# A change to a kernel

A Trainium2 kernel in raw Bass. Each change is traced through the code before it is run; then its result is given, and at the end why.

## The inputs

From the reference program:

~~~python
kernel_name = 'mk_flamingo_gated_d1_seqx_r4_439fe1'
~~~

The reference program's inputs, by name, type and shape:

~~~text
x: float32 [8, 256, 512]
ctx_2048: float32 [8, 256, 512]
g_xattn: float32 [1]
g_ffn: float32 [1]
L0_xattn_Wq: float32 [1024, 512]
L0_xattn_Wk: float32 [512, 128]
L0_xattn_Wv: float32 [512, 128]
L0_xattn_Wsk: float32 [512, 128]
L0_xattn_Wsv: float32 [512, 128]
L0_xattn_Wo: float32 [512, 512]
L0_ffn_w_router: float32 [512, 128]
L0_ffn_w_gate: float32 [512, 2048]
L0_ffn_w_up: float32 [512, 2048]
L0_ffn_w_down: float32 [256, 512]
L0_ffn_amplitudes: float32 [128, 8, 2]
L0_ffn_expert_scale: float32 [128]
L0_ffn_shared_w_gate: float32 [512, 512]
L0_ffn_shared_w_up: float32 [512, 512]
L0_ffn_shared_w_down: float32 [512, 512]
~~~

## The kernel

This version passes the check below. Parts that the changes do not touch are left out, as marked.

~~~python
from contextlib import ExitStack
import numpy as np
import concourse.bass as bass
from concourse import mybir
ALU = mybir.AluOpType
ACT = mybir.ActivationFunctionType
AX = mybir.AxisListType
F32 = mybir.dt.float32
F32R = mybir.dt.float32r
P = 128
B, T, HID = 8, 256, 512
H, HK = 32, 8
G = H // HK
D = HID // H
W = 64
NB = T // W
HC = HID // P
TB = T // P
NT = B * TB
# ... lines 20 to 25 stand in the diff
FS = 512
FFN_EPS = 1e-8
NG = 4
GT = B * T // NG
def wait_alone(eng, sem, value, passed):
    eng.wait_ge(sem, value)
    eng.sem_inc(passed, 1)
def newton_rsqrt(dve, done, count, var_eps, root, rstd, tmp):
    def link(ins):
        count[0] += 1
        ins.then_inc(done, 1)
        dve.wait_ge(done, count[0])
    link(dve.reciprocal(rstd, root))
    link(dve.tensor_tensor(tmp, rstd, rstd, ALU.mult))
    link(dve.tensor_tensor(tmp, tmp, var_eps, ALU.mult))
    link(dve.tensor_scalar(tmp, tmp, -0.5, 1.5, ALU.mult, ALU.add))
    link(dve.tensor_tensor(rstd, rstd, tmp, ALU.mult))
def build_attention(nc, ctx, a, X, ident, x1_stats):
    def sb(name, shape, dt=F32):
        return ctx.enter_context(nc.sbuf_tensor(name, shape, dt))
    def ps(name, shape):
        return ctx.enter_context(nc.psum_tensor(name, shape, F32))
    def sem(name):
        return ctx.enter_context(nc.semaphore(name))
    WQ = {h: sb(f"wq_{h}", [P, 2 * HC, HID], F32R) for h in ("hi", "lo")}
    WKV = {h: sb(f"wkv_{h}", [P, 4, HC, P], F32R) for h in ("hi", "lo")}
    WO = {h: sb(f"wo_{h}", [P, HC, HID], F32R) for h in ("hi", "lo")}
    ctx_rows = sb("ctx_rows", [P, TB, HID])
    xn = sb("xn", [P, TB, HID])
    AT = {h: sb(f"actT_{h}", [P, 2 * HC, T], F32R) for h in ("hi", "lo")}
    Q = {h: sb(f"qT_{h}", [P, 2, NB, 2, W], F32R) for h in ("hi", "lo")}
    K = {h: sb(f"kT_{h}", [P, NB, 2, W], F32R) for h in ("hi", "lo")}
    KM = {h: sb(f"kmask_{h}", [P, 2, NB * 2 * W], F32R) for h in ("hi", "lo")}
    VT = sb("vT", [P, NB, 2, W])
    VA = sb("v_ones", [P, NB, HK, 2 * D])
    bias = sb("bias", [P, HK * 2, 4 * W])
    SC = sb("scores_sb", [P, RING, 2, 4 * W])
    NM = sb("neg_max", [P, RING, 2])
    PT = sb("probsT", [P, 2, 2 * NB, G, W])
    OS = sb("oT_sums", [P, T])
    RI = sb("inv_sums", [P, TB, G])
    O = sb("o_rows", [P, TB, HID])
    OT = {h: sb(f"oT_{h}", [P, TB, HC, P], F32R) for h in ("hi", "lo")}
    stage = PT[:, :, :, :, :].rearrange("p b h r q -> p (b h r q)").rearrange("p (s n) -> p s n", s=4)
    rel_pen = SC[:, 0, :, :]
    head_rows = sb("head_rows", [P, HK])
    slopes = sb("slopes", [P, 2 * HK])
    stats = sb("stats", [P, NT, 6])
    mv = sb("mean_var", [P, NT, 2])
    var_eps = sb("var_eps", [P, NT])
# ... lines 76 to 93 stand in the diff
    v_turned, v_ready, km_ready = sem("v_turned"), sem("v_ready"), sem("km_ready")
    scores_mm, sc_done, exp_done, probs_t = sem("scores_mm"), sem("sc_done"), sem("exp_done"), sem("probs_t")
# ... lines 96 to 103 stand in the diff
    wo_d = a["L0_xattn_Wo"].rearrange("(c p) n -> p c n", p=P)
    kv_d = [a[f"L0_xattn_{n}"].rearrange("(c p) n -> p c n", p=P) for n in ("Wsk", "Wk", "Wsv", "Wv")]
    def q_order(part, c):
        return part[:, c, :].rearrange("p (r g d) -> p g r d", r=G, g=HK)
    halves = []
    for c in range(2 * HC):
        halves.append((wq_d[:, c, :], {h: q_order(WQ[h], c) for h in WQ}, ("g r d", dict(g=HK, r=G))))
    for m in range(4):
        halves.append((kv_d[m], {h: WKV[h][:, m] for h in WKV}, ("c n", dict(c=HC))))
    for c in range(HC):
        halves.append((wo_d[:, c, :], {h: WO[h][:, c, :] for h in WO}, None))
    def raw(n):
        v = stage[:, (n // 2) % 4, (n % 2) * HID:(n % 2 + 1) * HID]
        shape = halves[n][2]
        return v.rearrange(f"p ({shape[0]}) -> p {shape[0]}", **shape[1]) if shape else v
    def probs_out(eng, nce, b, u):
        g, i = divmod(u, NB)
        if i < 2 and g >= 2:
            eng.wait_ge(pv_mm, b * HK + g - 1)
        eng.wait_ge(probs_t, b * UNITS + u + 1)
        first = 1 if i == 0 else 0
        dst = PT[:, g % 2, 2 * i + first:2 * i + 2].rearrange("p h r q -> p (h r q)")
        src = PX[:, u % 2, first:2].rearrange("p h k q -> p (h k q)")
        if u % 2 == 0:
# ... lines 128 to 159 stand in the diff
                    pool.wait_ge(proj_lo, b * 5 + 5)
                if g >= 2:
                    pool.wait_ge(scores_mm, b * UNITS + NB * (g - 1))
                for h in ("hi", "lo"):
# ... lines 164 to 221 stand in the diff
        def link(ins):
# ... lines 223 to 330 stand in the diff
        def turn_probs(b, u):
            g, i = divmod(u, NB)
            pe.wait_ge(exp_done, b * 2 * UNITS + 2 * u + 2)
            if u >= 2:
                pe.wait_ge(pt_done[u % 2], b * UNITS // 2 + u // 2)
            first = 1 if i == 0 else 0
            for h in range(first, 2):
                for pp in range(2):
                    ins = pe.transpose(PX[:, u % 2, h, pp, :], SC[:, u % RING, pp, (h - first) * P:(h - first + 1) * P],
                                       ident[:])
            ins.then_inc(probs_t, 1)
        def times_v(b, g):
            if g == 0:
                pe.wait_ge(v_ready, b + 1)
# ... lines 345 to 351 stand in the diff
                    ins = pe.matmul(PO[32 * r:32 * r + 2 * D, j * W:j * W + n], VA[:, j, g, :],
                                    PT[:, g % 2, 2 * j + 1:2 * j + 1 + n // W, r, :],
                                    start=j == 0, stop=j == NB - 1, skip_group_check=True)
# ... lines 355 to 416 stand in the diff
    def ps(name, shape):
        return ctx.enter_context(nc.psum_tensor(name, shape, F32))
    def sem(name):
        return ctx.enter_context(nc.semaphore(name))
    TOK = B * T
    XT = {h: sb(f"xnT_{h}", [P, HC, TOK], F32R) for h in ("hi", "lo")}
    big = sb("big", [P, 4, TOK])
    hT = big[:, :, :]
    mixed, cB = big[:, 0:2, :], big[:, 2, :]
    WB = {h: sb(f"w_{h}", [P, 2, 2, 4 * P], F32R) for h in ("hi", "lo")}
    raw = sb("w_raw", [P, 2, 2, 4 * P])
    DL = {h: sb(f"down_{h}", [P, 2, 4, P], F32R) for h in ("hi", "lo")}
    PR_ = sb("probs", [P, NT, E + 4])
    left = sb("probs_left", [P, NT * (E + 4)])
    probs_left = left[:, :].rearrange("p (t e) -> p t e", t=NT)
    coeffT = left[:, 0:TOK]
    SG = sb("silu_gate", [P, 2, GT])
    BS = sb("basis", [P, 2, GT])
    xn, logitsT = BS, SG
    MR = sb("mix_column", [P, P])
    amp = sb("amp", [P, KB, 2])
    amp2 = sb("amp2", [P, KB])
    mix = sb("mix", [P, KB])
    escale = sb("escale", [P, 1])
    col = {n: sb(n, [P, 1]) for n in ("mix_sum", "gate_f", "tanh_gate_f")}
    mv = sb("mean_var1", [P, NT, 2])
    ln = {n: sb(n, [P, NT]) for n in ("var_eps1", "root1", "rstd1", "tmp1")}
    top8 = sb("top8", [P, NT, 8])
    per_tile = {n: sb(n, [P, NT]) for n in ("row_max", "row_sum", "row_inv", "top_sum", "top_inv")}
    PT = ps("ps_turn", [P, 2, GT])
    PG = ps("ps_gate", [P, 2, GT])
    PU = ps("ps_up", [P, 2, GT])
    consts_in, chain, root_done, tg_done = sem("f_consts"), sem("f_chain"), sem("f_root"), sem("f_tg")
    ve_done, ready = sem("f_var"), sem("f_ready")
    raw_in = [sem("raw_in0"), sem("raw_in1")]
    w_hi, w_lo = sem("w_hi_done"), sem("w_lo_done")
    xn_ready, xn_t, xT_hi, xT_lo = sem("f_xn"), sem("f_xnT"), sem("f_xT_hi"), sem("f_xT_lo")
    router_mm, logits_out, logits_t, logits_in = sem("router_mm"), sem("logits_out"), sem("logits_t"), sem("logits_in")
    shifted, exp_done, coeff_done, coeff_t, coeff_out = (
        sem("shifted"), sem("f_exp"), sem("coeff_done"), sem("coeff_t"), sem("coeff_out"))
    gate_mm, up_mm, silu_done, prod_done, basis_done, acc_done = (
        sem("gate_mm"), sem("up_mm"), sem("silu_done"), sem("prod_done"), sem("basis_done"), sem("acc_done"))
    mr_ready, cb_mm, cb_out = sem("mr_ready"), sem("cb_mm"), sem("cb_out")
    sd_hi, sd_lo, sd_mm, sd_out = sem("sd_hi"), sem("sd_lo"), sem("sd_mm"), sem("sd_out")
    d_hi, d_lo, d_mm, d_out, stored = sem("d_hi"), sem("d_lo"), sem("d_mm"), sem("d_out"), sem("stored")
# ... lines 462 to 469 left out
    def _(sp):
        for dst, src in ((amp[:], a["L0_ffn_amplitudes"]), (escale[:], a["L0_ffn_expert_scale"].rearrange("(e o) -> e o", o=1)),
                         (col["gate_f"][:], a["g_ffn"].partition_broadcast(P))):
            sp.dma_start(dst, src).then_inc(consts_in, 16)
        def load(idx, slot, first, second):
            if not isinstance(idx, int) or idx >= 2:
                sp.wait_ge(w_lo, (idx - 1) * 2)
            sp.dma_start(raw[:, slot, 0, :].rearrange("p (c n) -> p c n", c=first.shape[1])
                         if first.shape[1] * first.shape[2] == 4 * P else
                         raw[:, slot, 0, 0:2 * P].rearrange("p (c n) -> p c n", c=2), first).then_inc(raw_in[slot], 16)
            sp.dma_start(raw[:, slot, 1, :].rearrange("p (c n) -> p c n", c=second.shape[1])
                         if second.shape[1] * second.shape[2] == 4 * P else
                         raw[:, slot, 0, 2 * P:4 * P].rearrange("p (c n) -> p c n", c=2), second).then_inc(raw_in[slot], 16)
# ... lines 483 to 496 left out
        with sp.Fori(0, NT) as t:
            sp.wait_ge(d_out, t + 1)
            sp.dma_start(out_t[:, bass.ds(t, 1)], X[:, bass.ds(t, 1), :]).then_inc(stored, 16)
        sp.wait_ge(stored, 16 * NT)
# ... lines 501 to 503 left out
    def _(pool):
        pool.memset(PR_[:, :, E:E + 4], -5.0).then_inc(ready, 1)
        def split_lo(idx, slot, width=4 * P):
            pool.wait_ge(w_hi, idx * 2 + 2)
            for half in range(2):
                h, lo = (half, 0) if width == 4 * P else (0, half * width)
                where = (slice(None), slot, h, slice(lo, lo + width))
                pool.tensor_tensor(WB["lo"][where], raw[where], WB["hi"][where].bitcast(F32),
                                   ALU.subtract).then_inc(w_lo, 1)
# ... lines 513 to 515 left out
        pool.wait_ge(sd_hi, NT)
        pool.wait_ge(sd_lo, NT)
        pool.memset(mixed, 0.0).then_inc(ready, 1)
        pool.wait_ge(ready, 2)
        def add_up(e, i):
            for t in range(NG):
                pool.wait_ge(basis_done, e * NG + t + 1)
                dst = mixed[:, i, t * GT:(t + 1) * GT]
                pool.tensor_tensor(dst, dst, BS[:, t % 2, :], ALU.add).then_inc(acc_done, 1)
# ... lines 525 to 529 left out
    def _(act):
        def split_hi(idx, slot, used=None, width=4 * P):
            act.wait_ge(raw_in[slot], (idx - slot) * 16 + 32)
            if used:
                act.wait_ge(*used)
            for half in range(2):
                h, lo = (half, 0) if width == 4 * P else (0, half * width)
                where = (slice(None), slot, h, slice(lo, lo + width))
                act.activation(WB["hi"][where], raw[where], ACT.Copy).then_inc(w_hi, 1)
        act.wait_ge(consts_in, 48)
        act.activation(col["tanh_gate_f"][:], col["gate_f"][:], ACT.Tanh).then_inc(tg_done, 1)
        split_hi(0, 0, width=2 * P)
        split_hi(1, 1)
        act.wait_ge(ve_done, 1)
        act.activation(ln["root1"][:], ln["var_eps1"][:], ACT.Sqrt).then_inc(root_done, 1)
        with act.Fori(0, NT // 2) as p:
            for s in range(2):
                act.wait_ge(xn_t, p * 2 + s + 1)
                act.activation(at_tile(XT["hi"], p * 2 + s), PT[:, s, :].rearrange("p (c n) -> p c n", c=HC),
                               ACT.Copy).then_inc(xT_hi, 1)
# ... lines 550 to 575 left out
            act.activation(DL["hi"][:, s, 0:chunks, :], at_tile(src, t), ACT.Copy).then_inc(done, 1)
# ... lines 577 to 614 left out
    def _(dve):
        count = [0]
        def link(ins):
            count[0] += 1
            ins.then_inc(chain, 1)
            dve.wait_ge(chain, count[0])
# ... lines 621 to 634 left out
        with dve.Fori(0, NT // 2) as p:
            for s in range(2):
                one = bass.ds(p * 2 + s, 1)
# ... lines 638 to 641 left out
                dve.tensor_tensor(at_tile(XT["lo"], p * 2 + s), PT[:, s, :].rearrange("p (c n) -> p c n", c=HC),
                                  at_tile(XT["hi"], p * 2 + s).bitcast(F32), ALU.subtract).then_inc(xT_lo, 1)
# ... lines 644 to 693 left out
            dve.tensor_tensor(DL["lo"][:, s, 0:chunks, :], at_tile(src, t), DL["hi"][:, s, 0:chunks, :].bitcast(F32),
                              ALU.subtract).then_inc(lo, 1)
        def add_rows(mm, done, t, s):
            row = X[:, bass.ds(t, 1), :].rearrange("p o d -> p (o d)")
# ... lines 698 to 736 left out
    def _(pe):
# ... lines 738 to 743 left out
        def proj(out, stat, mov, chunks):
            n = [(c, s, m) for c in range(chunks) for s, m in PASSES]
            for j, (c, s, m) in enumerate(n):
                ins = pe.matmul(out, stat(s, c), mov(m, c), start=j == 0, stop=j == len(n) - 1)
            return ins
# ... lines 749 to 831 left out
def build(nc, a, out):
    with ExitStack() as whole:
        X = whole.enter_context(nc.sbuf_tensor("x_rows", [P, NT, HID], F32))
        ident = whole.enter_context(nc.sbuf_tensor("ident", [P, P], F32))
        x1_stats = whole.enter_context(nc.sbuf_tensor("x1_stats", [P, NT, 6], F32))
# ... lines 837 to 866 left out
~~~

## The check

Each version is built for the chip and then run in the instruction-level simulator with its race detector on. The run must end, and the outputs must be finite and agree with the reference within bounds. A version can fail by a data race, a semaphore race, a deadlock, NaN or inf, wrong values, a read of memory that it has not written, or a refusal by the build. The simulator fills memory that was never written with NaN and refuses most reads of bytes that still belong to an earlier tile.

## Change 1, to the kernel above

~~~diff
--- before.py
+++ after.py
@@ -20,6 +20,7 @@
 UNITS = HK * NB
 RING = 4
 LN_EPS = 1e-5
+BANKS = 3
 MASKED = -3.0e38
 PASSES = (("hi", "hi"), ("lo", "hi"), ("hi", "lo"))
 E, TOPK, KB, FI = 128, 4, 8, 256
@@ -76,18 +77,17 @@
     root = sb("root", [P, NT])
     rstd = sb("rstd", [P, NT])
     tmp = sb("tmp", [P, NT])
-    eps = sb("eps", [P, 1])
     gate = sb("gate", [P, 1])
     tg = sb("tanh_gate", [P, 1])
     PJ = ps("ps_proj", [P, 2, HID])
-    PS = ps("ps_scores", [P, 2, 2, 4 * W])
+    PS = ps("ps_scores", [P, BANKS, 2, 4 * W])
     PX = ps("ps_probsT", [P, 2, 2, 2, P])
-    PO = ps("ps_oT", [P, HID])
-    PN = ps("ps_o", [P, HID])
-    consts_in, weights_in, x_in, ctx_in = sem("consts_in"), sem("weights_in"), sem("x_in"), sem("ctx_in")
-    stage_in = [sem(f"stage_in{s}") for s in range(4)]
-    weights_hi, weights_lo, chain, root_done, tg_done = (
-        sem("weights_hi"), sem("weights_lo"), sem("chain"), sem("root_done"), sem("tg_done"))
+    PON = ps("ps_o", [P, 2, T])
+    PO, PN = PON[:, 0, :], PON[:, 1, :]
+    consts_in, ident_in, x_in, ctx_in = sem("consts_in"), sem("ident_in"), [sem(f"x_in{n}") for n in range(B)], sem("ctx_in")
+    stage_in = [sem(f"stage_in{n}") for n in range(8)]
+    weights_hi, chain, root_done, tg_done = sem("weights_hi"), sem("chain"), sem("root_done"), sem("tg_done")
+    weights_lo = [sem("weights_lo_pool"), sem("weights_lo_dve")]
     pool_ready, dve_passed = sem("pool_ready"), sem("dve_passed")
     xn_ready, prep_t, prep_hi, prep_lo = sem("xn_ready"), sem("prep_t"), sem("prep_hi"), sem("prep_lo")
     proj_mm, proj_hi, proj_lo = sem("proj_mm"), sem("proj_hi"), sem("proj_lo")
@@ -96,8 +96,8 @@
     pt_done = [sem("pt_done_act"), sem("pt_done_dve")]
     pv_mm, oT_out, o_turned, inv_done, o_done = (
         sem("pv_mm"), sem("oT_out"), sem("o_turned"), sem("inv_done"), sem("o_done"))
-    oT_mm, oT_hi, oT_lo, wo_mm, x1_done, st_done = (
-        sem("oT_mm"), sem("oT_hi"), sem("oT_lo"), sem("wo_mm"), sem("x1_done"), sem("st_done"))
+    oT_mm, oT_hi, oT_lo, wo_mm, x1_done, ve_done = (
+        sem("oT_mm"), sem("oT_hi"), sem("oT_lo"), sem("wo_mm"), sem("x1_done"), sem("ve_done"))
     x_t = a["x"].rearrange("b (t p) d -> p b t d", p=P)
     ctx_t = a["ctx_2048"].rearrange("b (t p) d -> p b t d", p=P)
     wq_d = a["L0_xattn_Wq"].rearrange("(c p) n -> p c n", p=P)
@@ -128,32 +128,49 @@
             nce.activation(dst, src, ACT.Copy).then_inc(pt_done[0], 1)
         else:
             nce.tensor_copy(dst, src).then_inc(pt_done[1], 1)
+    def wait_split(eng, n):
+        eng.wait_ge(weights_lo[n % 2], n // 2 + 1)
+    def split_lo(eng, n):
+        eng.wait_ge(weights_hi, n + 1)
+        eng.tensor_tensor(halves[n][1]["lo"], raw(n), halves[n][1]["hi"].bitcast(F32),
+                          ALU.subtract).then_inc(weights_lo[n % 2], 1)
+    def tile_columns(i):
+        src, t = i // TB, i % TB
+        return slice(None), slice(src * HC, (src + 1) * HC), slice(t * P, (t + 1) * P)
+    def row(view, n):
+        return view[:, bass.ds(n, 1), :].rearrange("p o d -> p (o d)")
+    TURN, OUT = 2, 3
+    PV, PV_OUT, TURN_O, NORM = 7, 8, 9, 10
+    PREP = [6, 10, 14, 18]
     block = ctx.enter_context(nc.Block())
     @block.sync
     def _(sp):
-        sp.dma_start(X[:, 0:TB, :], x_t[:, 0]).then_inc(x_in, 16)
         sp.dma_start(ctx_rows[:], ctx_t[:, 0]).then_inc(ctx_in, 16)
-        for dst, src in ((ident[:], a["identity"]), (head_rows[:], a["head_rows"]), (slopes[:], a["slopes"]),
-                         (rel_pen, a["rel_pen"]), (gate[:], a["g_xattn"].partition_broadcast(P))):
-            sp.dma_start(dst, src).then_inc(consts_in, 16)
+        sp.dma_start(ident[:], a["identity"]).then_inc(ident_in, 16)
+        sp.dma_start(X[:, 0:TB, :], x_t[:, 0]).then_inc(x_in[0], 16)
         for n in range(len(halves)):
             if n >= 8:
-                sp.wait_ge(weights_lo, n - 8 + 2 - n % 2)
+                wait_split(sp, n - 8)
             src = halves[n][0]
             dst = stage[:, (n // 2) % 4, (n % 2) * HID:(n % 2 + 1) * HID]
             if len(src.shape) == 3:
                 dst = dst.rearrange("p (c n) -> p c n", c=HC)
-            sp.dma_start(dst, src).then_inc(stage_in[(n // 2) % 4], 16)
-            if n < B - 1:
-                sp.dma_start(X[:, TB * (n + 1):TB * (n + 2), :], x_t[:, n + 1]).then_inc(x_in, 16)
+            sp.dma_start(dst, src).then_inc(stage_in[n % 8], 16)
+            if n == 7:
+                for dst, src in ((head_rows[:], a["head_rows"]), (slopes[:], a["slopes"]), (rel_pen, a["rel_pen"]),
+                                 (gate[:], a["g_xattn"].partition_broadcast(P))):
+                    sp.dma_start(dst, src).then_inc(consts_in, 16)
+        for n in range(1, B):
+            sp.dma_start(X[:, TB * n:TB * (n + 1), :], x_t[:, n]).then_inc(x_in[n], 16)
         with sp.Fori(0, B - 1) as b:
             sp.wait_ge(prep_t, b * 4 + 2)
             sp.dma_start(ctx_rows[:], ctx_t[:, bass.ds(b + 1, 1)].rearrange("p b t d -> p (b t) d")).then_inc(ctx_in, 16)
     @block.gpsimd
     def _(pool):
         pool.memset(VA[:], 1.0).then_inc(pool_ready, 1)
-        pool.memset(eps[:], LN_EPS).then_inc(pool_ready, 1)
-        pool.wait_ge(consts_in, 80)
+        for n in range(0, len(halves), 2):
+            split_lo(pool, n)
+        pool.wait_ge(consts_in, 64)
         with pool.Fori(0, B) as b:
             for g in range(HK):
                 if g == 0:
@@ -164,58 +181,103 @@
                     pool.tensor_tensor(KM[h][:, g % 2, :], K[h][:].bitcast(F32).rearrange("p j s w -> p (j s w)"),
                                        head_rows[:, g:g + 1].broadcast_to([P, NB * 2 * W]),
                                        ALU.mult).then_inc(km_ready, 1)
+    def probs_out(eng, nce, b, u):
+        g, i = divmod(u, NB)
+        if i < 2 and g >= 2:
+            eng.wait_ge(pv_mm, b * HK + g - 1)
+        eng.wait_ge(probs_t, b * UNITS + u + 1)
+        first = 1 if i == 0 else 0
+        dst = PT[:, g % 2, 2 * i + first:2 * i + 2].rearrange("p h r q -> p (h r q)")
+        src = PX[:, u % 2, first:2].rearrange("p h k q -> p (h k q)")
+        if u % 2 == 0:
+            nce.activation(dst, src, ACT.Copy).then_inc(pt_done[0], 1)
+        else:
+            nce.tensor_copy(dst, src).then_inc(pt_done[1], 1)
     @block.scalar
     def _(act):
-        act.wait_ge(pool_ready, 2)
-        act.wait_ge(consts_in, 80)
+        def split_hi(n):
+            act.wait_ge(stage_in[n % 8], 16 * (n // 8) + 16)
+            act.activation(halves[n][1]["hi"], raw(n), ACT.Copy).then_inc(weights_hi, 1)
+        def prep(b, i):
+            act.wait_ge(prep_t, b * 4 + i + 1)
+            act.activation(AT["hi"][tile_columns(i)], PJ[:, i % 2, :].rearrange("p (c n) -> p c n", c=HC),
+                           ACT.Copy).then_inc(prep_hi, 1)
+        def proj_out(b, n):
+            act.wait_ge(proj_mm, b * 6 + n + 1)
+            if n < 4:
+                act.activation(Q["hi"][:, n // 2, :, n % 2, :],
+                               PJ[:, n % 2, 0:T].rearrange("p (i w) -> p i w", i=NB), ACT.Copy).then_inc(proj_hi, 1)
+            else:
+                dst = K["hi"] if n == 4 else VT
+                act.activation(dst[:].rearrange("p j s w -> p s j w"),
+                               PJ[:, n % 2, :].rearrange("p (s j w) -> p s j w", s=2, j=NB),
+                               ACT.Copy).then_inc(proj_hi, 1)
+        def exps(b, s):
+            n = 2 * W if s % NB == 0 else 4 * W
+            for pp in range(2):
+                act.wait_ge(sc_done, b * 2 * UNITS + 2 * s + pp + 1)
+                act.activation(SC[:, s % RING, pp, 0:n], SC[:, s % RING, pp, 0:n], ACT.Exp,
+                               bias=NM[:, s % RING, pp:pp + 1], scale=-1.0).then_inc(exp_done, 1)
+        def pv_out(b, g):
+            act.wait_ge(pv_mm, b * HK + g + 1)
+            if g >= 1:
+                act.wait_ge(o_turned, b * HK + g)
+            act.activation(OS[:], PO, ACT.Copy).then_inc(oT_out, 1)
+        def oT_high(b, t):
+            act.wait_ge(oT_mm, b * TB + t + 1)
+            act.activation(OT["hi"][:, t], PX[:, t].rearrange("p h k n -> p (h k) n"), ACT.Copy).then_inc(oT_hi, 1)
+        def boundary(b, before, after):
+            if before:
+                pv_out(b - 1, HK - 2)
+                probs_out(act, nc.scalar, b - 1, UNITS - 2)
+            if after:
+                proj_out(b, 0)
+                proj_out(b, 1)
+            if before:
+                pv_out(b - 1, HK - 1)
+            if after:
+                proj_out(b, 2)
+                proj_out(b, 3)
+            if before:
+                for t in range(TB):
+                    oT_high(b - 1, t)
+            if after:
+                proj_out(b, 4)
+                proj_out(b, 5)
+        def units(b, last):
+            for s in range(UNITS):
+                exps(b, s)
+                if s >= OUT and (s - OUT) % 2 == 0:
+                    probs_out(act, nc.scalar, b, s - OUT)
+                g, r = divmod(s - PV_OUT, NB)
+                if r == 0 and g >= 0:
+                    pv_out(b, g)
+                if not last and s - 1 in PREP:
+                    prep(b + 1, PREP.index(s - 1))
+        act.wait_ge(ve_done, 1)
+        act.activation(root[:, 0:TB], var_eps[:, 0:TB], ACT.Sqrt).then_inc(root_done, 1)
+        prep(0, 0)
+        prep(0, 1)
+        for n in range(4):
+            split_hi(n)
+        prep(0, 2)
+        prep(0, 3)
+        for n in range(4, 12):
+            split_hi(n)
+        act.wait_ge(ve_done, 2)
+        act.activation(root[:, TB:NT], var_eps[:, TB:NT], ACT.Sqrt).then_inc(root_done, 1)
+        boundary(0, False, True)
+        for n in range(12, len(halves)):
+            split_hi(n)
+        act.wait_ge(consts_in, 64)
         act.activation(tg[:], gate[:], ACT.Tanh).then_inc(tg_done, 1)
-        def split_hi(n):
-            act.wait_ge(stage_in[(n // 2) % 4], 32 * (n // 8) + 32)
-            for_part = halves[n][1]["hi"]
-            act.activation(for_part, raw(n), ACT.Copy).then_inc(weights_hi, 1)
-        for n in range(8):
-            split_hi(n)
-        act.wait_ge(st_done, 1)
-        act.activation(root[:], var_eps[:], ACT.Sqrt).then_inc(root_done, 1)
-        for n in range(8, len(halves)):
-            split_hi(n)
-        with act.Fori(0, B) as b:
-            for i in range(4):
-                act.wait_ge(prep_t, b * 4 + i + 1)
-                src, t = i // 2, i % 2
-                act.activation(AT["hi"][:, src * HC:(src + 1) * HC, t * P:(t + 1) * P],
-                               PJ[:, i % 2, :].rearrange("p (c n) -> p c n", c=HC), ACT.Copy).then_inc(prep_hi, 1)
-            for n in range(6):
-                act.wait_ge(proj_mm, b * 6 + n + 1)
-                if n < 4:
-                    act.activation(Q["hi"][:, n // 2, :, n % 2, :],
-                                   PJ[:, n % 2, 0:T].rearrange("p (i w) -> p i w", i=NB), ACT.Copy).then_inc(proj_hi, 1)
-                else:
-                    dst = K["hi"] if n == 4 else VT
-                    act.activation(dst[:].rearrange("p j s w -> p s j w"),
-                                   PJ[:, n % 2, :].rearrange("p (s j w) -> p s j w", s=2, j=NB),
-                                   ACT.Copy).then_inc(proj_hi, 1)
-            for s in range(UNITS + 12):
-                if s < UNITS:
-                    i = s % NB
-                    n = 2 * W if i == 0 else 4 * W
-                    for pp in range(2):
-                        act.wait_ge(sc_done, b * 2 * UNITS + 2 * s + pp + 1)
-                        act.activation(SC[:, s % RING, pp, 0:n], SC[:, s % RING, pp, 0:n], ACT.Exp,
-                                       bias=NM[:, s % RING, pp:pp + 1], scale=-1.0).then_inc(exp_done, 1)
-                u = s - 3
-                if 0 <= u < UNITS and u % 2 == 0:
-                    probs_out(act, nc.scalar, b, u)
-                g, r = divmod(s - 8, NB)
-                if r == 0 and 0 <= g < HK:
-                    act.wait_ge(pv_mm, b * HK + g + 1)
-                    if g >= 1:
-                        act.wait_ge(o_turned, b * HK + g)
-                    act.activation(OS[:], PO[:, 0:T], ACT.Copy).then_inc(oT_out, 1)
-            for t in range(TB):
-                act.wait_ge(oT_mm, b * TB + t + 1)
-                act.activation(OT["hi"][:, t], PJ[:, t, :].rearrange("p (c n) -> p c n", c=HC),
-                               ACT.Copy).then_inc(oT_hi, 1)
+        units(0, False)
+        with act.Fori(1, B - 1) as b:
+            boundary(b, True, True)
+            units(b, False)
+        boundary(B - 1, True, True)
+        units(B - 1, True)
+        boundary(B, True, False)
     @block.vector
     def _(dve):
         count = [0]
@@ -223,108 +285,191 @@
             count[0] += 1
             ins.then_inc(chain, 1)
             dve.wait_ge(chain, count[0])
-        dve.wait_ge(consts_in, 80)
+        def row_stats(first, last):
+            for t in range(first, last):
+                dve.wait_ge(x_in[t // TB], 16)
+                link(dve.bn_stats(stats[:, t, :], X[:, t, :]))
+                ins = dve.bn_aggr(mv[:, t, :], stats[:, t, :])
+            link(ins)
+            ts = slice(first, last)
+            dve.tensor_scalar(var_eps[:, ts], mv[:, ts, 1], LN_EPS, None, ALU.add).then_inc(ve_done, 1)
+        def inverse_roots(first, last):
+            dve.wait_ge(root_done, 1 if first == 0 else 2)
+            ts = slice(first, last)
+            newton_rsqrt(dve, chain, count, var_eps[:, ts], root[:, ts], rstd[:, ts], tmp[:, ts])
+        def normalise(b, t):
+            one = bass.ds(b * TB + t, 1)
+            dve.tensor_scalar(xn[:, t, :], row(X, b * TB + t), mv[:, one, 0], rstd[:, one],
+                              ALU.subtract, ALU.mult).then_inc(xn_ready, 1)
+        def prep(b, i):
+            dve.wait_ge(prep_hi, b * 4 + i + 1)
+            dve.tensor_tensor(AT["lo"][tile_columns(i)], PJ[:, i % 2, :].rearrange("p (c n) -> p c n", c=HC),
+                              AT["hi"][tile_columns(i)].bitcast(F32), ALU.subtract).then_inc(prep_lo, 1)
+        def proj_out(b, n):
+            dve.wait_ge(proj_hi, b * 6 + n + 1)
+            if n < 4:
+                dve.tensor_tensor(Q["lo"][:, n // 2, :, n % 2, :],
+                                  PJ[:, n % 2, 0:T].rearrange("p (i w) -> p i w", i=NB),
+                                  Q["hi"][:, n // 2, :, n % 2, :].bitcast(F32), ALU.subtract).then_inc(proj_lo, 1)
+            else:
+                dve.tensor_tensor(K["lo"][:].rearrange("p j s w -> p s j w"),
+                                  PJ[:, n % 2, :].rearrange("p (s j w) -> p s j w", s=2, j=NB),
+                                  K["hi"][:].bitcast(F32).rearrange("p j s w -> p s j w"),
+                                  ALU.subtract).then_inc(proj_lo, 1)
+        def maxima(b, s):
+            g, i = divmod(s, NB)
+            n = 2 * W if i == 0 else 4 * W
+            if s >= RING:
+                dve.wait_ge(probs_t, b * UNITS + s - RING + 1)
+            wait_alone(dve, scores_mm, b * UNITS + s + 1, dve_passed)
+            for pp in range(2):
+                dve.tensor_tensor_reduce(SC[:, s % RING, pp, 0:n], PS[:, s % BANKS, pp, 0:n],
+                                         bias[:, 2 * g + pp, 4 * W - n:4 * W], -float(D) ** -0.5, 3e38,
+                                         ALU.add, ALU.min, NM[:, s % RING, pp:pp + 1]).then_inc(sc_done, 1)
+        def norm(b, g):
+            dve.wait_ge(o_turned, b * HK + g + 1)
+            v = PN.rearrange("p (t r e) -> p t r e", t=TB, r=G)
+            dve.reciprocal(RI[:], v[:, :, :, D]).then_inc(inv_done, 1)
+            dve.wait_ge(inv_done, b * HK + g + 1)
+            dve.tensor_tensor(O[:, :, g * G * D:(g + 1) * G * D].rearrange("p t (r d) -> p t r d", r=G),
+                              v[:, :, :, 0:D], RI[:].unsqueeze(3).broadcast_to([P, TB, G, D]),
+                              ALU.mult).then_inc(o_done, 1)
+        def oT_low(b, t):
+            dve.wait_ge(oT_hi, b * TB + t + 1)
+            dve.tensor_tensor(OT["lo"][:, t], PX[:, t].rearrange("p h k n -> p (h k) n"),
+                              OT["hi"][:, t].bitcast(F32), ALU.subtract).then_inc(oT_lo, 1)
+        def residual(b, t):
+            x1 = row(X, b * TB + t)
+            dve.wait_ge(wo_mm, b * TB + t + 1)
+            dve.scalar_tensor_tensor(out=x1, in0=PS[:, t].rearrange("p k n -> p (k n)"), scalar=tg[:, 0:1],
+                                     in1=x1, op0=ALU.mult, op1=ALU.add).then_inc(x1_done, 1)
+            dve.wait_ge(x1_done, b * TB + t + 1)
+            dve.bn_stats(row(x1_stats, b * TB + t), x1)
+        def boundary(b, before, after):
+            if before:
+                probs_out(dve, nc.vector, b - 1, UNITS - 3)
+                norm(b - 1, HK - 2)
+                probs_out(dve, nc.vector, b - 1, UNITS - 1)
+            if after:
+                for n in range(3):
+                    proj_out(b, n)
+            if before:
+                norm(b - 1, HK - 1)
+            if after:
+                proj_out(b, 3)
+            if before:
+                for t in range(TB):
+                    oT_low(b - 1, t)
+            if after:
+                proj_out(b, 4)
+            if before:
+                for t in range(TB):
+                    residual(b - 1, t)
+            if after:
+                dve.wait_ge(v_turned, b + 1)
+                dve.tensor_copy(VA[:, :, :, 0:D], PJ[:, 0, :].rearrange("p (j g d) -> p j g d", j=NB, g=HK)
+                                ).then_inc(v_ready, 1)
+        def units(b, last):
+            for s in range(UNITS):
+                maxima(b, s)
+                if s >= OUT and (s - OUT) % 2 == 1:
+                    probs_out(dve, nc.vector, b, s - OUT)
+                g, r = divmod(s - NORM, NB)
+                if r == 0 and g >= 0:
+                    norm(b, g)
+                if not last:
+                    if s < TB:
+                        normalise(b + 1, s)
+                    if s - 2 in PREP:
+                        prep(b + 1, PREP.index(s - 2))
+        row_stats(0, TB)
+        inverse_roots(0, TB)
+        for t in range(TB):
+            normalise(0, t)
+        prep(0, 0)
+        prep(0, 1)
+        split_lo(dve, 1)
+        split_lo(dve, 3)
+        prep(0, 2)
+        prep(0, 3)
+        for n in range(5, 12, 2):
+            split_lo(dve, n)
+        dve.wait_ge(consts_in, 64)
         for k in range(2 * HK):
             ins = dve.scalar_tensor_tensor(out=bias[:, k, :], in0=rel_pen[:, 0, :], scalar=slopes[:, k:k + 1],
                                            in1=rel_pen[:, 1, :], op0=ALU.mult, op1=ALU.add)
         link(ins)
-        def split_lo(n):
-            dve.wait_ge(weights_hi, n + 1)
-            dve.tensor_tensor(halves[n][1]["lo"], raw(n), halves[n][1]["hi"].bitcast(F32),
-                              ALU.subtract).then_inc(weights_lo, 1)
-        for n in range(8):
-            split_lo(n)
-        for t in range(NT):
-            dve.wait_ge(x_in, 16 * (t // TB + 1))
-            link(dve.bn_stats(stats[:, t, :], X[:, t, :]))
-            ins = dve.bn_aggr(mv[:, t, :], stats[:, t, :])
-        link(ins)
-        dve.wait_ge(pool_ready, 2)
-        link(dve.tensor_scalar(var_eps[:], mv[:, :, 1], LN_EPS, None, ALU.add))
-        dve.tensor_copy(tmp[:], var_eps[:]).then_inc(st_done, 1)
-        dve.wait_ge(root_done, 1)
-        newton_rsqrt(dve, chain, count, var_eps[:], root[:], rstd[:], tmp[:])
-        for n in range(8, len(halves)):
-            split_lo(n)
+        row_stats(TB, NT)
+        boundary(0, False, True)
+        inverse_roots(TB, NT)
+        for n in range(13, len(halves), 2):
+            split_lo(dve, n)
+        dve.wait_ge(pool_ready, 1)
         dve.wait_ge(tg_done, 1)
-        with dve.Fori(0, B) as b:
-            for t in range(TB):
-                dve.tensor_scalar(xn[:, t, :], X[:, bass.ds(b * TB + t, 1), :].rearrange("p o d -> p (o d)"),
-                                  mv[:, bass.ds(b * TB + t, 1), 0], rstd[:, bass.ds(b * TB + t, 1)],
-                                  ALU.subtract, ALU.mult).then_inc(xn_ready, 1)
-            for i in range(4):
-                dve.wait_ge(prep_hi, b * 4 + i + 1)
-                src, t = i // 2, i % 2
-                where = (slice(None), slice(src * HC, (src + 1) * HC), slice(t * P, (t + 1) * P))
-                dve.tensor_tensor(AT["lo"][where], PJ[:, i % 2, :].rearrange("p (c n) -> p c n", c=HC),
-                                  AT["hi"][where].bitcast(F32), ALU.subtract).then_inc(prep_lo, 1)
-            for n in range(5):
-                dve.wait_ge(proj_hi, b * 6 + n + 1)
-                if n < 4:
-                    dve.tensor_tensor(Q["lo"][:, n // 2, :, n % 2, :],
-                                      PJ[:, n % 2, 0:T].rearrange("p (i w) -> p i w", i=NB),
-                                      Q["hi"][:, n // 2, :, n % 2, :].bitcast(F32), ALU.subtract).then_inc(proj_lo, 1)
-                else:
-                    dve.tensor_tensor(K["lo"][:].rearrange("p j s w -> p s j w"),
-                                      PJ[:, n % 2, :].rearrange("p (s j w) -> p s j w", s=2, j=NB),
-                                      K["hi"][:].bitcast(F32).rearrange("p j s w -> p s j w"),
-                                      ALU.subtract).then_inc(proj_lo, 1)
-            dve.wait_ge(v_turned, b + 1)
-            dve.tensor_copy(VA[:, :, :, 0:D], PJ[:, 0, :].rearrange("p (j g d) -> p j g d", j=NB, g=HK)
-                            ).then_inc(v_ready, 1)
-            for s in range(UNITS + 12):
-                if s < UNITS:
-                    g, i = divmod(s, NB)
-                    n = 2 * W if i == 0 else 4 * W
-                    if s >= RING:
-                        dve.wait_ge(probs_t, b * UNITS + s - RING + 1)
-                    wait_alone(dve, scores_mm, b * UNITS + s + 1, dve_passed)
-                    for pp in range(2):
-                        dve.tensor_tensor_reduce(SC[:, s % RING, pp, 0:n], PS[:, s % 2, pp, 0:n],
-                                                 bias[:, 2 * g + pp, 4 * W - n:4 * W], -float(D) ** -0.5, 3e38,
-                                                 ALU.add, ALU.min, NM[:, s % RING, pp:pp + 1]).then_inc(sc_done, 1)
-                u = s - 3
-                if 0 <= u < UNITS and u % 2 == 1:
-                    probs_out(dve, nc.vector, b, u)
-                g, r = divmod(s - 10, NB)
-                if r == 0 and 0 <= g < HK:
-                    dve.wait_ge(o_turned, b * HK + g + 1)
-                    v = PN[:, 0:T].rearrange("p (t r e) -> p t r e", t=TB, r=G)
-                    dve.reciprocal(RI[:], v[:, :, :, D]).then_inc(inv_done, 1)
-                    dve.wait_ge(inv_done, b * HK + g + 1)
-                    dve.tensor_tensor(O[:, :, g * G * D:(g + 1) * G * D].rearrange("p t (r d) -> p t r d", r=G),
-                                      v[:, :, :, 0:D], RI[:].unsqueeze(3).broadcast_to([P, TB, G, D]),
-                                      ALU.mult).then_inc(o_done, 1)
-            for t in range(TB):
-                dve.wait_ge(oT_hi, b * TB + t + 1)
-                dve.tensor_tensor(OT["lo"][:, t], PJ[:, t, :].rearrange("p (c n) -> p c n", c=HC),
-                                  OT["hi"][:, t].bitcast(F32), ALU.subtract).then_inc(oT_lo, 1)
-            for t in range(TB):
-                row = X[:, bass.ds(b * TB + t, 1), :].rearrange("p o d -> p (o d)")
-                dve.wait_ge(wo_mm, b * TB + t + 1)
-                dve.scalar_tensor_tensor(out=row, in0=PS[:, t].rearrange("p k n -> p (k n)"), scalar=tg[:, 0:1],
-                                         in1=row, op0=ALU.mult, op1=ALU.add).then_inc(x1_done, 1)
-                dve.wait_ge(x1_done, b * TB + t + 1)
-                dve.bn_stats(x1_stats[:, bass.ds(b * TB + t, 1), :].rearrange("p o d -> p (o d)"), row)
+        units(0, False)
+        with dve.Fori(1, B - 1) as b:
+            boundary(b, True, True)
+            units(b, False)
+        boundary(B - 1, True, True)
+        units(B - 1, True)
+        boundary(B, True, False)
     @block.tensor
     def _(pe):
-        pe.wait_ge(consts_in, 80)
-        pe.wait_ge(weights_lo, len(halves))
-        def proj(out, stat, mov, chunks):
-            n = [(c, s, m) for c in chunks for s, m in PASSES]
-            for j, (c, s, m) in enumerate(n):
-                ins = pe.matmul(out, stat(s, c), mov(m, c), start=j == 0, stop=j == len(n) - 1)
+        def product(out, stat, mov, chunks, before=None):
+            for c in chunks:
+                if before:
+                    before(c)
+                for j, (s, m) in enumerate(PASSES):
+                    ins = pe.matmul(out, stat(s, c), mov(m, c), start=c == chunks[0] and j == 0,
+                                    stop=c == chunks[-1] and j == 2)
             return ins
-        def score(b, s):
+        def prep(b, i):
+            src, t = i // TB, i % TB
+            if src == 0:
+                pe.wait_ge(ctx_in, b * 16 + 16)
+            else:
+                pe.wait_ge(xn_ready, b * TB + t + 1)
+            if i >= 2:
+                pe.wait_ge(prep_lo, b * 4 + i - 1)
+            rows = ctx_rows if src == 0 else xn
+            for c in range(HC):
+                ins = pe.transpose(PJ[:, i % 2, c * P:(c + 1) * P], rows[:, t, c * P:(c + 1) * P], ident[:])
+            ins.then_inc(prep_t, 1)
+        def proj(b, n, first):
+            if n == 0:
+                pe.wait_ge(prep_lo, b * 4 + 4)
+            if n >= 2:
+                pe.wait_ge(proj_lo, b * 5 + n - 1)
+            if n < 4:
+                ins = product(PJ[:, n % 2, 0:T], lambda h, c: WQ[h][:, c, n * P:(n + 1) * P],
+                              lambda h, c: AT[h][:, c, :], range(2 * HC),
+                              (lambda c: wait_split(pe, c)) if first and n == 0 else None)
+            else:
+                for src in range(2):
+                    if first:
+                        wait_split(pe, 2 * HC + 2 * (n - 4) + src)
+                    ins = product(PJ[:, n % 2, src * T:(src + 1) * T],
+                                  lambda h, c: WKV[h][:, 2 * (n - 4) + src, c, :],
+                                  lambda h, c: AT[h][:, src * HC + c, :], range(HC))
+            ins.then_inc(proj_mm, 1)
+        def turn_v(b):
+            pe.wait_ge(proj_hi, b * 6 + 6)
+            pe.wait_ge(proj_lo, b * 5 + 5)
+            for j in range(NB):
+                ins = pe.transpose(PJ[:, 0, j * P:(j + 1) * P], VT[:, j].rearrange("p s w -> p (s w)"), ident[:])
+            ins.then_inc(v_turned, 1)
+        def score(b, s, first):
             g, i = divmod(s, NB)
             n = 2 * W if i == 0 else 4 * W
             if i == 0:
                 pe.wait_ge(km_ready, b * 2 * HK + 2 * (g + 1))
-            if s >= 2:
-                pe.wait_ge(sc_done, b * 2 * UNITS + 2 * (s - 1))
+            if s >= BANKS:
+                pe.wait_ge(sc_done, b * 2 * UNITS + 2 * (s - BANKS + 1))
+            elif s < TB and not first:
+                pe.wait_ge(x1_done, (b - 1) * TB + s + 1)
             for pp in range(2):
                 for j, (sp_, mp) in enumerate(PASSES):
-                    ins = pe.matmul(PS[:, s % 2, pp, 0:n], Q[sp_][:, pp, i].rearrange("p r w -> p (r w)"),
+                    ins = pe.matmul(PS[:, s % BANKS, pp, 0:n], Q[sp_][:, pp, i].rearrange("p r w -> p (r w)"),
                                     KM[mp][:, g % 2, (i + 1) * 2 * W - n:(i + 1) * 2 * W],
                                     start=j == 0, stop=j == 2)
             ins.then_inc(scores_mm, 1)
@@ -345,7 +490,7 @@
             for e in range(2):
                 pe.wait_ge(pt_done[e], b * UNITS // 2 + 2 * (g + 1))
             if g >= 1:
-                pe.wait_ge(oT_out, b * HK + g)
+                pe.wait_ge(o_done, b * HK + g)
             for j in range(NB):
                 n = min(2 * W, T - j * W)
                 for r in range(G):
@@ -355,62 +500,73 @@
             ins.then_inc(pv_mm, 1)
         def turn_o(b, g):
             pe.wait_ge(oT_out, b * HK + g + 1)
-            if g >= 1:
-                pe.wait_ge(o_done, b * HK + g)
             for t in range(TB):
                 ins = pe.transpose(PN[:, t * P:(t + 1) * P], OS[:, t * P:(t + 1) * P], ident[:])
             ins.then_inc(o_turned, 1)
-        with pe.Fori(0, B) as b:
-            for i in range(4):
-                src, t = i // 2, i % 2
-                if src == 0:
-                    pe.wait_ge(ctx_in, b * 16 + 16)
-                else:
-                    pe.wait_ge(xn_ready, b * TB + t + 1)
-                if i >= 2:
-                    pe.wait_ge(prep_lo, b * 4 + i - 1)
-                rows = ctx_rows if src == 0 else xn
-                for c in range(HC):
-                    ins = pe.transpose(PJ[:, i % 2, c * P:(c + 1) * P], rows[:, t, c * P:(c + 1) * P], ident[:])
-                ins.then_inc(prep_t, 1)
-            pe.wait_ge(prep_lo, b * 4 + 4)
-            for n in range(4):
-                if n >= 2:
-                    pe.wait_ge(proj_lo, b * 5 + n - 1)
-                proj(PJ[:, n % 2, 0:T], lambda h, c: WQ[h][:, c, n * P:(n + 1) * P], lambda h, c: AT[h][:, c, :],
-                     range(2 * HC)).then_inc(proj_mm, 1)
-            for n in range(4, 6):
-                pe.wait_ge(proj_lo, b * 5 + n - 1)
-                for src in range(2):
-                    ins = proj(PJ[:, n % 2, src * T:(src + 1) * T],
-                               lambda h, c: WKV[h][:, 2 * (n - 4) + src, c, :],
-                               lambda h, c: AT[h][:, src * HC + c, :], range(HC))
-                ins.then_inc(proj_mm, 1)
-            pe.wait_ge(proj_hi, b * 6 + 6)
-            pe.wait_ge(proj_lo, b * 5 + 5)
-            for j in range(NB):
-                ins = pe.transpose(PJ[:, 0, j * P:(j + 1) * P], VT[:, j].rearrange("p s w -> p (s w)"), ident[:])
-            ins.then_inc(v_turned, 1)
-            for s in range(UNITS + 12):
-                if s < UNITS:
-                    score(b, s)
-                if 0 <= s - 2 < UNITS:
-                    turn_probs(b, s - 2)
-                g, r = divmod(s - 7, NB)
-                if r == 0 and 0 <= g < HK:
+        def boundary(b, before, after):
+            first = not before
+            if before:
+                turn_probs(b - 1, UNITS - 2)
+                turn_o(b - 1, HK - 2)
+            if after:
+                proj(b, 0, first)
+            if before:
+                turn_probs(b - 1, UNITS - 1)
+            if after:
+                proj(b, 1, first)
+            if before:
+                times_v(b - 1, HK - 1)
+            if after:
+                proj(b, 2, first)
+            if before:
+                turn_o(b - 1, HK - 1)
+            if after:
+                proj(b, 3, first)
+            if before:
+                pe.wait_ge(o_done, (b - 1) * HK + HK)
+                for t in range(TB):
+                    for c in range(HC):
+                        ins = pe.transpose(PX[:, t].rearrange("p h k n -> p (h k) n")[:, c, :],
+                                           O[:, t, c * P:(c + 1) * P], ident[:])
+                    ins.then_inc(oT_mm, 1)
+            if after:
+                proj(b, 4, first)
+                proj(b, 5, first)
+            if before:
+                for t in range(TB):
+                    pe.wait_ge(oT_lo, (b - 1) * TB + t + 1)
+                    product(PS[:, t].rearrange("p k n -> p (k n)"), lambda h, c: OT[h][:, t, c, :],
+                            lambda h, c: WO[h][:, c, :], range(HC)).then_inc(wo_mm, 1)
+            if after:
+                turn_v(b)
+        def units(b, first, last):
+            for s in range(UNITS):
+                score(b, s, first)
+                if s >= TURN:
+                    turn_probs(b, s - TURN)
+                g, r = divmod(s - PV, NB)
+                if r == 0 and g >= 0:
                     times_v(b, g)
-                g, r = divmod(s - 9, NB)
-                if r == 0 and 0 <= g < HK:
+                g, r = divmod(s - TURN_O, NB)
+                if r == 0 and g >= 0:
                     turn_o(b, g)
-            pe.wait_ge(o_done, b * HK + HK)
-            for t in range(TB):
-                for c in range(HC):
-                    ins = pe.transpose(PJ[:, t, c * P:(c + 1) * P], O[:, t, c * P:(c + 1) * P], ident[:])
-                ins.then_inc(oT_mm, 1)
-            for t in range(TB):
-                pe.wait_ge(oT_lo, b * TB + t + 1)
-                proj(PS[:, t].rearrange("p k n -> p (k n)"), lambda h, c: OT[h][:, t, c, :],
-                     lambda h, c: WO[h][:, c, :], range(HC)).then_inc(wo_mm, 1)
+                if not last and s in PREP:
+                    if s == PREP[0]:
+                        pe.wait_ge(v_ready, b + 1)
+                    prep(b + 1, PREP.index(s))
+        pe.wait_ge(ident_in, 16)
+        for i in range(4):
+            prep(0, i)
+        boundary(0, False, True)
+        units(0, True, False)
+        for n in range(3 * HC, 4 * HC):
+            wait_split(pe, n)
+        with pe.Fori(1, B - 1) as b:
+            boundary(b, True, True)
+            units(b, False, False)
+        boundary(B - 1, True, True)
+        units(B - 1, False, True)
+        boundary(B, True, False)
 def build_ffn(nc, ctx, a, X, ident, x1_stats, out):
     def sb(name, shape, dt=F32):
         return ctx.enter_context(nc.sbuf_tensor(name, shape, dt))
~~~

### Trace

1. The hunks, in order.
   - `BANKS = 3` is added. `eps` goes, `PS` grows to three banks, and `PO`/`PN` become halves of `PON`.
   - `x_in` is split per batch, `stage_in` into eight and `weights_lo` into two. `ident_in` and `ve_done` are new.
   - SP reorders its loads. Pool takes the even weight splits. A second, identical `probs_out` is defined.
   - ACT, DVE and PE are re-cut into `boundary` and `units`, so that batch b's projections overlap the tail of batch b-1. oT moves from `PJ` to `PX`. `times_v` waits on `o_done`.

2. PSUM space. `PJ` has 2 banks, `PS` 3 × 2 × 256 × 4 B = 3 banks, `PX` 2 and `PON` 2 × 256 × 4 = 2048 B, one bank. The sum is 8, and the Trainium skill's PSUM page gives 8 banks. It fits exactly.

3. Do `PO` and `PN` collide in one bank?
   - `times_v(g)` waits `o_done >= b*HK+g`, which is norm(g-1) finished. `pv_out(g)` waits `pv_mm`, `turn_o(g)` waits `oT_out`, and norm(g) waits `o_turned`.
   - So PE, ACT, PE and DVE take the bank in turn.
   - For g=0 the wait is `v_ready`, which DVE raises after norm(b-1,7).
   - The `start` of `times_v` clears bits over the bank, PN's included, but PN's data have been consumed. The transposes come after PO's group has stopped and been copied. No conflict remains.

4. Weight staging. There are 8+4+4 = 16 halves.
   - DMA n goes to `stage_in[n % 8]`, and ACT waits 16 for n<8 and 32 after. DMA 8 is issued only after `wait_split(sp, 0)`, so two DMAs never share a semaphore in flight.
   - `weights_lo[0]` is raised only by Pool and `[1]` only by DVE, each in rising n. `n // 2 + 1` is therefore exact: n=15 needs 8 on DVE's.
   - `consts_in` now has four DMAs, and every wait is 64. `ident_in` is waited by PE before its first transpose.

5. Startup deadlock?
   - SP's half 15 needs split 7, which DVE does before `row_stats(TB, NT)`. The x loads for batches 1 to 7 follow half 15, and DVE reaches its wait on them after splits 1 to 11.
   - ACT's `ve_done, 2` follows its splits 0 to 11. Pool's splits 12 and 14 need `weights_hi` 13 and 15, which ACT gives after boundary(0). That boundary needs PE, DVE and Pool's splits 0 to 10, not 12 and 14.
   - PE's first scores need `km_ready`, after Pool's last split. No cycle.

6. Staging lies in `PT`. Could a probability overwrite an unsplit half? `probs_out(0,0)` needs `probs_t`, so a score, so `km_ready`, which Pool raises after all its splits. DVE's maxima follow its own split 15. Closed. `rel_pen` in `SC` slot 0 is read for `bias` before any maxima.

7. `VA`: Pool writes all of it with 1.0, but DVE's copy in `boundary(0, False, True)` comes before `dve.wait_ge(pool_ready, 1)`. Is the memset ordered before the copy?
   - PE's proj(0,0) calls `wait_split(pe, 0)`, raised by Pool's split 0, which is issued after the memset. DVE's copy waits `v_turned` from the same PE.
   - The Trainium skill's PSUM page gives GpSimd's queue as strict FIFO. Its GPSIMD page says that consecutive Pool instructions are no barrier between cores, but each core finishes its share of N before starting N+1, and an instruction completes only when all eight have.
   - Split 0's completion therefore implies the memset's. Ordered, transitively; the later `pool_ready` wait is redundant.

8. Score ring. Unit s uses bank s%3. For s=3 PE waits `sc_done >= 2*(1)`, unit 0 done; for s=31 it waits 58, unit 28 done, also bank 1.
   - Across batches, `residual` uses banks 0 and 1. Units 0 and 1 wait `x1_done >= (b-1)*2+s+1`. Bank 2 was last read by unit 29, consumed before turn_probs(29).
   - The Wo product's write to banks 0 and 1 follows `oT_lo`, which DVE raises after its maxima 30 and 31.
   - `SC` slots 0 to 3 for the new batch: DVE has waited for `probs_t` of unit 31 in the boundary.

9. `PX` for oT. Its transposes follow `times_v(b-1, 7)`, which waits both `pt_done` for units 30 and 31, and `o_done`. turn_probs(b,0) and (b,1) follow PE's `oT_lo` waits, after both readers. Good.

10. Boundary schedule by hand. After units, PE has turned 29, done times_v(6) at s=31 and turn_o(5) at s=29. ACT has copied 28 and pv_out(5); DVE has copied 27 and norm(5).
    - The boundary adds turns 30 and 31, turn_o(6), times_v(7), copies 29, 30 and 31, and norms 6 and 7: every missing item once.
    - turn_probs(30) needs ACT's 28, done. turn_o(6) needs pv_out(6), ACT's first item. turn_probs(31) needs DVE's 29, its first item. times_v(7) needs copies 30 and 31 and norm(6), all before ACT's or DVE's blocking waits.
    - proj 2 needs DVE proj_out 0. turn_o(7) needs pv_out(7), after ACT proj_out 0 and 1. DVE's proj_out 2 needs ACT's, after pv_out(7). Proj 4 and 5, Wo and turn_v follow without a cycle.

11. Prefetch. At s=6 PE waits `v_ready >= b+1` and writes `PJ` bank 0. Bank 1 was released by `proj_hi` before turn_v. At s=14, i=2 needs DVE's prep 0 from s=8, itself after ACT's at s=7.
    - `AT` is rewritten only after `prep_t`, issued behind all proj(b) on PE, whose matmuls complete in program order.
    - `xn` is rewritten at s=0 and 1, after its transposes were seen through `prep_hi`. `rstd` for batch 1 on is ready from `inverse_roots(TB, NT)`. Fori 1..6 plus the ends 0 and 7 cover all batches.

12. Middle trip of a group, g=3: times_v at s=19 needs norm(2) at DVE s=18, which needs turn_o(2) at PE s=17, which needs pv_out(2) at ACT s=16, which needs times_v(2) at s=15. Scores up to 18 never need times_v(3). It advances.

13. Reuse across batches. `Q`, `K` and `VT` are overwritten after proj matmuls that sit behind all old scores and the old turn_v. Pool's last `K` read is covered by `km_ready`. `OT` and `O` follow PE order. Wo's halves 12 to 15 are waited before boundary(1).

14. Forecast: no fault was found in the printed lines. The riskiest new access is the copy into `VA` ahead of its `pool_ready` wait, closed by `wait_split(pe, c)` and `v_turned`. The version should pass.

Verdict before the run: it passes the check (chance of passing: 84 in 100).

### Result

The version passed the check.

## Why change 1 passed

A near version failed with a semaphore race:

~~~text
SemaphoreRace: Activation (I-186) waits for semaphore $104 stage_in0 >= 16, which can be met by SP (I-55) (incremented it to 16) and also by SP (I-56) (incremented it to 32): on hardware the wait may pass after either.
~~~

From that version to this one:

~~~diff
--- before.py
+++ after.py
@@ -85,6 +85,6 @@
     PON = ps("ps_o", [P, 2, T])
     PO, PN = PON[:, 0, :], PON[:, 1, :]
-    consts_in, ident_in, x_in, ctx_in = sem("consts_in"), sem("ident_in"), sem("x_in"), sem("ctx_in")
-    stage_in = [sem(f"stage_in{s}") for s in range(4)]
+    consts_in, ident_in, x_in, ctx_in = sem("consts_in"), sem("ident_in"), [sem(f"x_in{n}") for n in range(B)], sem("ctx_in")
+    stage_in = [sem(f"stage_in{n}") for n in range(8)]
     weights_hi, chain, root_done, tg_done = sem("weights_hi"), sem("chain"), sem("root_done"), sem("tg_done")
     weights_lo = [sem("weights_lo_pool"), sem("weights_lo_dve")]
@@ -148,5 +148,5 @@
         sp.dma_start(ctx_rows[:], ctx_t[:, 0]).then_inc(ctx_in, 16)
         sp.dma_start(ident[:], a["identity"]).then_inc(ident_in, 16)
-        sp.dma_start(X[:, 0:TB, :], x_t[:, 0]).then_inc(x_in, 16)
+        sp.dma_start(X[:, 0:TB, :], x_t[:, 0]).then_inc(x_in[0], 16)
         for n in range(len(halves)):
             if n >= 8:
@@ -156,5 +156,5 @@
             if len(src.shape) == 3:
                 dst = dst.rearrange("p (c n) -> p c n", c=HC)
-            sp.dma_start(dst, src).then_inc(stage_in[(n // 2) % 4], 16)
+            sp.dma_start(dst, src).then_inc(stage_in[n % 8], 16)
             if n == 7:
                 for dst, src in ((head_rows[:], a["head_rows"]), (slopes[:], a["slopes"]), (rel_pen, a["rel_pen"]),
@@ -162,5 +162,5 @@
                     sp.dma_start(dst, src).then_inc(consts_in, 16)
         for n in range(1, B):
-            sp.dma_start(X[:, TB * n:TB * (n + 1), :], x_t[:, n]).then_inc(x_in, 16)
+            sp.dma_start(X[:, TB * n:TB * (n + 1), :], x_t[:, n]).then_inc(x_in[n], 16)
         with sp.Fori(0, B - 1) as b:
             sp.wait_ge(prep_t, b * 4 + 2)
@@ -197,5 +197,5 @@
     def _(act):
         def split_hi(n):
-            act.wait_ge(stage_in[(n // 2) % 4], 32 * (n // 8) + 16 * (n % 2) + 16)
+            act.wait_ge(stage_in[n % 8], 16 * (n // 8) + 16)
             act.activation(halves[n][1]["hi"], raw(n), ACT.Copy).then_inc(weights_hi, 1)
         def prep(b, i):
@@ -288,5 +288,5 @@
         def row_stats(first, last):
             for t in range(first, last):
-                dve.wait_ge(x_in, 16 * (t // TB + 1))
+                dve.wait_ge(x_in[t // TB], 16)
                 link(dve.bn_stats(stats[:, t, :], X[:, t, :]))
                 ins = dve.bn_aggr(mv[:, t, :], stats[:, t, :])
~~~

The place most easily broken is SP's staging of the 16 weight halves. It issues the first eight DMAs without waiting on a split, and ACT now consumes each half as it lands.

In the near version halves 0 and 1 both incremented `stage_in[(n // 2) % 4]`, index 0, while ACT's wait for half 0 was `32 * (n // 8) + 16 * (n % 2) + 16`, which is 16. The message says just this: `stage_in0 >= 16` can be met by I-55 or by I-56.

The passing version increments `stage_in[n % 8]` and waits `16 * (n // 8) + 16`. From n=8 on, DMA n reuses the semaphore of DMA n-8 only after `wait_split(sp, n - 8)`, which follows ACT's own wait on DMA n-8. So one staging DMA per semaphore is in flight.

The rule is in the Trainium skill's DMA page: each participating engine adds its own 1, so two DMAs in flight on one semaphore can fill a count before the first has fully landed. The page reports stale reads on trn2 from this. The message states the checker's form of it.

The kernel before the change also shared one semaphore between two halves, but ACT waited `32 * (n // 8) + 32`, the total of both.

The trace in hindsight. Step 4 decided the tied risk: `stage_in[n % 8]`, waits of 16 for n<8 and 32 after, and DMA 8 held behind `wait_split(sp, 0)`. The recount agrees, including 8 on DVE's `weights_lo` for n=15 and 64 for the four `consts_in` DMAs.

Step 10's list of what the boundary adds leaves out `turn_o(7)` and `pv_out` of 6 and 7, which its next lines use. The bank total of 8, the 58 awaited at s=31, and the chain 15, 16, 17, 18, 19 for g=3 also recount correctly.

Step 14 named the `VA` copy as riskiest, whereas the near run broke at the staging semaphores. The pass agrees with step 7's ordering of the `VA` memset in the simulator; chip behaviour was not run.

To carry over. When a consumer changes from waiting for a whole group of DMAs to waiting for each one, check that each DMA in flight has its own semaphore, and that its reuse is held behind the wait for the earlier DMA or behind that DMA's completion.
